# A change to a kernel

A Trainium2 kernel in raw Bass. Each change is traced through the code before it is run; then its result is given, and at the end why.

## The inputs

From the reference program:

~~~python
kernel_name = 'mk_seq_preln_d1_jaxref_r8_c4ad2c'
~~~

The reference program's inputs, by name, type and shape:

~~~text
L0_attn_x: float32 [8, 512, 128]
L0_attn_Wq: float32 [128, 16, 64]
L0_attn_bq: float32 [16, 64]
L0_attn_Wk: float32 [128, 16, 64]
L0_attn_bk: float32 [16, 64]
L0_attn_Wv: float32 [128, 16, 64]
L0_attn_bv: float32 [16, 64]
L0_attn_Wo: float32 [16, 64, 128]
L0_attn_bo: float32 [128]
L0_attn_gamma: float32 [128]
L0_attn_beta: float32 [128]
L0_ffn_router_w: float32 [64, 128]
L0_ffn_e_bias: float32 [64]
L0_ffn_Wg: float32 [64, 128, 64]
L0_ffn_Wu: float32 [64, 128, 64]
L0_ffn_Wd: float32 [64, 64, 128]
L0_ffn_SWg: float32 [128, 128]
L0_ffn_SWu: float32 [128, 128]
L0_ffn_SWd: float32 [128, 128]
~~~

## The kernel

This version passes the check below. Parts that the changes do not touch are left out, as marked.

~~~python
from contextlib import ExitStack
import concourse.bass as bass
from concourse import mybir
P = 128
F32 = mybir.dt.float32
F16 = mybir.dt.float16
BF16 = mybir.dt.bfloat16
ALU = mybir.AluOpType
ACT = mybir.ActivationFunctionType
AX = mybir.AxisListType
B, S, D = 8, 512, 128
H, K = 16, 64
HP = H // 2
PAIRS = B * HP
QT = S // P
TOK = B * S
NT = TOK // P
E, G, TOPG, TOPK = 64, 8, 4, 8
EG = E // G
EP = E // 2
TILES = EP + 1
ROUTE_SCALE = 2.5
LN_EPS, POST_EPS = 1e-5, 1e-3
ROW_SCALE = 1024.0
EXP_SHIFT = 5.0
Q1, Q2, K1, K2 = range(4)
ZQH, ZQL, ZKH, ZKL = range(4)
UNROLL = HP
FIRST, LAST = 4, 60
def layer(nc, x, Wq, bq, Wk, bk, Wv, bv, Wo, bo, gamma, beta, router_w, e_bias,
          Wg, Wu, Wd, SWg, SWu, SWd, out):
    with ExitStack() as ctx:
        def sem(name):
            return ctx.enter_context(nc.semaphore(name))
        ARENA = 53100
        arena = ctx.enter_context(nc.sbuf_tensor("arena", [P, ARENA], F32))
        top = [0]
        def take(words, at=None):
            if at is None:
                at = top[0]
                top[0] += words
                assert top[0] <= ARENA, top[0]
            return arena[:, at:at + words]
        def f16(ap):
            return ap.bitcast(F16)
        xn = take(NT * D).rearrange("p (t d) -> p t d", t=NT)
        xT_hi = f16(take(TOK // 2))
        xT_lo = f16(take(TOK // 2))
        ident = take(P)
        ident16 = f16(take(P // 2))
# ... lines 51 to 64 left out
        stack = f16(take(4 * 2 * 4 * S // 2)).rearrange("p (r h k q) -> p r h k q", r=4, h=2, k=4)
        flat = f16(take(2 * 4 * S // 2)).rearrange("p (r k q) -> p r k q", r=2, k=4)
        v_hi = f16(take(2 * QT * 2 * (K + 1) // 2)).rearrange("p (r t h c) -> p r t h c", r=2, t=QT, h=2)
# ... lines 68 to 70 left out
        num = num_flat.rearrange("p (r t h q) -> p r t h q", r=2, t=QT, h=2)
        num_hi = num_flat.bitcast(BF16).rearrange("p (r t h q w) -> p r t h q w", r=2, t=QT, h=2, w=2)
        numlo_at = top[0]
        num_lo = f16(take(2 * QT * 2 * S // 2)).rearrange("p (r t h q) -> p r t h q", r=2, t=QT, h=2)
        ctxn = take(2 * QT * P).rearrange("p (r t c) -> p r t c", r=2, t=QT)
        ctxT_hi = f16(take(2 * S // 2)).rearrange("p (r q) -> p r q", r=2)
        ctxT_lo = f16(take(2 * S // 2)).rearrange("p (r q) -> p r q", r=2)
        rmax = take(2 * QT * 2).rearrange("p (r t h) -> p r t h", r=2, t=QT)
        negmax = f16(take(2 * QT)).rearrange("p (r t h) -> p r t h", r=2, t=QT)
# ... lines 80 to 107 left out
        ysb = take(S, d_at + 10 * S)
        bank = [ctx.enter_context(nc.psum_tensor(f"bank{i}", [P, 1024], F32)) for i in range(4)]
        ps_st = [bank[0], bank[1]]
        ps_max = bank[2]
        ps_ctx = bank[3][:, 0:512]
        ps_misc = bank[3][:, 512:1024]
        ps8 = [bank[i // 2][:, (i % 2) * 512:(i % 2) * 512 + 512] for i in range(8)]
        in_x = sem("in_x")
        in_w = sem("in_w")
        in_small = sem("in_small")
        in_again = sem("in_again")
# ... lines 119 to 128 left out
        qk_proj = sem("qk_proj")
# ... lines 130 to 133 left out
        v_lo_done = sem("v_lo_done")
        stacked = [sem("stacked0"), sem("stacked1")]
        max_scores = sem("max_scores")
        max_done = sem("max_done")
        negmax_done = sem("negmax_done")
        maxrow_ps = sem("maxrow_ps")
        maxrow = sem("maxrow")
        maxrow2 = [sem("maxrow2_0"), sem("maxrow2_1")]
        scores_t = sem("scores_t")
        exp_done = sem("exp_done")
        lo_pool = sem("lo_pool")
        lo_dve = sem("lo_dve")
        ctx_ps = sem("ctx_ps")
        rden_done = sem("rden_done")
        ctx_done = sem("ctx_done")
        ctx_t = sem("ctx_t")
        ctx_hi = sem("ctx_hi")
        ctx_lo = sem("ctx_lo")
        y_ps = sem("y_ps")
        y_added = sem("y_added")
# ... lines 154 to 175 left out
        def wait(eng, s, value):
            if isinstance(value, int) and value <= 0:
                return
            eng.wait_ge(s, value)
        def upto(value, most):
            return min(value, most) if isinstance(value, int) else value
        def valid(pair, off=0):
            return not isinstance(pair, int) or 0 <= pair + off < PAIRS
        def steps(run, eng):
            for p in range(-3, FIRST):
                run(p, p % UNROLL, p // HP)
            with eng.Fori(0, (LAST - FIRST) // UNROLL) as i:
                for u in range(UNROLL):
                    run(i * UNROLL + (FIRST + u), (FIRST + u) % UNROLL, i + (FIRST + u) // HP)
            for p in range(LAST, PAIRS + 2):
                run(p, p % UNROLL, p // HP)
        def batch_of(u, batch, off):
            return (u + off) % HP, batch + (u + off) // HP
        block = ctx.enter_context(nc.Block())
        @block.sync
        def _(sp):
            xv = x.rearrange("b (t p) d -> p (b t) d", p=P)
            for c in range(4):
                n = NT // 4
                sp.dma_start(xn[:, c * n:(c + 1) * n, :], xv[:, c * n:(c + 1) * n, :]).then_inc(in_x, 16)
            sp.dma_start(raw_q, Wq.rearrange("d h k -> d (h k)")).then_inc(in_w, 16)
            sp.dma_start(raw_k, Wk.rearrange("d h k -> d (h k)")).then_inc(in_w, 16)
            sp.dma_start(raw_v, Wv.rearrange("d h k -> d (h k)")).then_inc(in_w, 16)
            sp.dma_start(raw_o.rearrange("p (n c) -> p n c", n=HP),
                         Wo.rearrange("h k d -> (h k) d").rearrange("(n p) d -> p n d", p=P)).then_inc(in_w, 16)
            with nc.allow_non_contiguous_dma(reason="small vectors"):
                for dst, src in ((bq8, bq), (bk_c, bk), (bv_c, bv)):
                    sp.dma_start(dst, src.rearrange("h k -> (h k)").rearrange("(n p) -> p n", p=P)).then_inc(in_small, 16)
                for dst, src in ((gamma_b, gamma), (beta_b, beta), (bo_b, bo), (ebias_b, e_bias)):
                    sp.dma_start(dst, src.partition_broadcast(P)).then_inc(in_small, 16)
            sp.dma_start(router_raw[0:E, :], router_w).then_inc(in_small, 16)
            def run(p, u, batch):
                t, m = p + 3, p + 1
                wait(sp, scores_t, upto(4 * p, 4 * PAIRS))
                if valid(t):
                    r, z, odd = (u + 3) % 4, (u + 3) % 2, (u + 3) % 2
                    sp.wait_ge(qk_lo, 2 * t + 2)
                    for h in range(2):
                        a = flat[h * K:(h + 1) * K, z, :, :]
                        high, low = stack[0:K, r, h, :, :], stack[K:P, r, h, :, :]
                        sp.dma_start(high[:, Q1:Q2 + 1, :], a[:, ZQH:ZQH + 1, :].broadcast_to([K, 2, S])).then_inc(stacked[odd], 16)
                        sp.dma_start(high[:, K1:K2 + 1, :], a[:, ZKH:ZKL + 1, :]).then_inc(stacked[odd], 16)
                        sp.dma_start(low[:, Q1:K1 + 1:2, :], a[:, ZQL:ZKH + 1, :]).then_inc(stacked[odd], 16)
                if valid(m):
                    r, odd = (u + 1) % 4, (u + 1) % 2
                    sp.wait_ge(maxrow, m + 1)
                    sp.dma_start(stack[K:K + 2, r, 1, Q2, :], stack[K:K + 2, r, 0, Q2, :]).then_inc(maxrow2[odd], 16)
            steps(run, sp)
            sp.wait_ge(y_added, PAIRS)
            sp.dma_start(x_again, xv).then_inc(in_again, 16)
            sp.dma_start(raw_g[:, 0, :], SWg).then_inc(in_ffn, 16)
            sp.dma_start(raw_u[:, 0, :], SWu).then_inc(in_ffn, 16)
            sp.dma_start(raw_d[:, 0, :], SWd).then_inc(in_ffn, 16)
            sp.dma_start(raw_g[:, 1:, :].rearrange("p t (e i) -> p (t e) i", e=2), Wg.rearrange("e h i -> h e i")).then_inc(in_ffn, 16)
            sp.dma_start(raw_u[:, 1:, :].rearrange("p t (e i) -> p (t e) i", e=2), Wu.rearrange("e h i -> h e i")).then_inc(in_ffn, 16)
            sp.dma_start(raw_d[:, 1:, :], Wd.rearrange("e i h -> (e i) h").rearrange("(t p) h -> p t h", p=P)).then_inc(in_ffn, 16)
            ov = out.rearrange("b (t p) d -> b p t d", p=P)
            for n in range(B):
                sp.wait_ge(out_ready, n + 1)
                sp.dma_start(ov[n], xn[:, n * QT:(n + 1) * QT, :]).then_inc(out_sent, 16)
            sp.wait_ge(out_sent, 16 * B)
        @block.gpsimd
        def _(pool):
            pool.memset(ident, 0.0).then_inc(pool_const, 1)
            pool.wait_ge(pool_const, 1)
            pool.affine_select(out=ident, in_=ident, compare_op=ALU.not_equal, fill=1.0, base=0,
# ... lines 247 to 252 left out
            pool.memset(ones, 1.0).then_inc(pool_const, 1)
            pool.memset(v_hi[:, :, :, :, K:K + 1], 1.0).then_inc(pool_const, 1)
            pool.wait_ge(pool_const, 6)
            def run(p, u, batch):
                def lo(s):
                    pool.wait_ge(exp_done, 4 * p + s + 1)
                    if s == 0:
                        wait(pool, ctx_ps, 4 * (p - 2) + 4)
                    pool.tensor_tensor(num_lo[:, u % 2, s, :, :], num[:, u % 2, s, :, :],
                                       num_hi[:, u % 2, s, :, :, 1], ALU.subtract).then_inc(lo_pool, 1)
                if valid(p):
                    for s in range(3):
                        lo(s)
# ... lines 266 to 273 left out
            def tile(t, r):
                pool.wait_ge(hid_hi_done, t + 1)
                wait(pool, down_done, t - 2)
                pool.tensor_tensor(hid_lo[:, r % 3, :], hid[:, r % 3, :], hid_hi[:, r % 3, :],
                                   ALU.subtract).then_inc(hid_lo_done, 1)
# ... lines 279 to 284 left out
        def _(act):
            n_act = [0]
            def step(ins):
                ins.then_inc(act_step, 1)
                n_act[0] += 1
            act.wait_ge(dve_step, A_VAR)
            nc.scalar.activation(stat[:, 7, :], stat[:, 6, :], ACT.Sqrt).then_inc(a_rstd, 1)
            act.wait_ge(in_w, 64)
            act.wait_ge(in_small, 8 * 16)
            step(nc.scalar.activation(wq_hi, raw_q.rearrange("p (n c) -> p n c", n=HP), ACT.Copy, scale=K ** -0.5))
            step(nc.scalar.activation(wk_hi, raw_k.rearrange("p (n c) -> p n c", n=HP), ACT.Copy))
            step(nc.scalar.activation(wv_hi, raw_v.rearrange("p (n c) -> p n c", n=HP), ACT.Copy))
            step(nc.scalar.activation(wo_hi, raw_o.rearrange("p (n c) -> p n c", n=HP), ACT.Copy))
            act.wait_ge(pool_const, 2)
            step(nc.scalar.activation(ident16, ident, ACT.Copy))
            act.wait_ge(router_t, 1)
            step(nc.scalar.activation(router_hi, ps8[6][:, 0:E], ACT.Copy))
            def hi_block(n, ready, done):
                act.wait_ge(ready, n + 1)
                nc.scalar.activation(xT_hi[:, n * S:(n + 1) * S], ps8[n % 4], ACT.Copy).then_inc(done, 1)
            for n in range(B):
                hi_block(n, tr_a, tr_a_hi)
            def run(p, u, batch):
                t = p + 3
                def hi(which, psum, n):
                    act.wait_ge(qk_proj, 2 * t + which + 1)
                    if which == 0 and (not isinstance(t, int) or t >= 2):
                        act.wait_ge(max_scores, 4 * (t - 2) + 1)
                    bias = (bq8, bk_c)[which]
                    nc.scalar.activation(flat[:, (u + 3) % 2, (ZQH, ZKH)[which], :], ps_misc, ACT.Identity,
                                         bias=bias[:, n:n + 1]).then_inc(qk_hi, 1)
                for s in range(4):
                    if valid(p):
                        act.wait_ge(scores_t, 4 * p + s + 1)
                        if s == 0:
                            wait(act, ctx_ps, 4 * (p - 2) + 4)
                        nc.scalar.activation(num[:, u % 2, s, :, :],
                                             ps_st[s % 2][:, :].rearrange("p (h q) -> p h q", h=2),
                                             ACT.Exp).then_inc(exp_done, 1)
                    if valid(p, -1):
                        h, q0 = s // 2, 2 * (s % 2)
                        act.wait_ge(rden_done, 4 * (p - 1) + s + 1)
                        if s == 0:
                            wait(act, ctx_t, p - 3 + 1)
                        for q in range(2):
                            last = nc.scalar.activation(ctxn[:, (u + 1) % 2, q0 + q, h * K:(h + 1) * K],
                                                        ps_ctx[:, q * P:q * P + K], ACT.Copy,
                                                        scale=rden[:, s % 2, q:q + 1])
                        last.then_inc(ctx_done, 1)
                    if s == 0 and valid(t):
                        hi(0, ps_misc, batch_of(u, batch, 3)[0])
                    if s == 1 and valid(t):
                        hi(1, ps_misc, batch_of(u, batch, 3)[0])
                    if s == 2 and valid(p):
                        act.wait_ge(v_proj, p + 1)
                        wait(act, ctx_ps, 4 * (p - 2) + 4)
                        nc.scalar.activation(v_hi[:, u % 2, :, :, 0:K],
                                             ps_misc.rearrange("p (t h c) -> p t h c", t=QT, h=2),
                                             ACT.Copy).then_inc(v_hi_done, 1)
                    if s == 0 and valid(p, -2):
                        act.wait_ge(ctx_t, p - 2 + 1)
                        wait(act, y_ps, p - 4 + 1)
                        nc.scalar.activation(ctxT_hi[:, u % 2, :], ps_ctx, ACT.Copy).then_inc(ctx_hi, 1)
                    if s == 2 and valid(p, 1):
                        act.wait_ge(maxrow_ps, p + 1 + 1)
                        nc.scalar.activation(stack[K:K + 2, (u + 1) % 4, 0, Q2, :], ps_ctx[K:K + 2, :],
                                             ACT.Copy).then_inc(maxrow, 1)
            steps(run, act)
            act.wait_ge(in_ffn, 6 * 16)
            act.wait_ge(dve_step, C_VAR1)
            nc.scalar.activation(stat[:, 7, :], stat[:, 6, :], ACT.Sqrt).then_inc(a_rstd, 1)
            for dst, src in ((gate_hi, raw_g), (up_hi, raw_u), (down_hi, raw_d)):
                nc.scalar.activation(dst, src, ACT.Copy).then_inc(ffn_w_hi, 1)
            act.wait_ge(dve_step, C_VAR2)
            nc.scalar.activation(stat[:, 7, :], stat[:, 6, :], ACT.Sqrt).then_inc(a_rstd, 1)
            for n in range(B):
                hi_block(n, tr_c, tr_c_hi)
            for n in range(NT * E // 512):
                act.wait_ge(logits, n + 1)
                nc.scalar.activation(scores[:, 8 * n:8 * n + 8, :], ps8[4 + n].rearrange("p (t e) -> p t e", t=8),
                                     ACT.Sigmoid).then_inc(sigm, 1)
            for n in range(NT // 4):
                act.wait_ge(coef_t, n + 1)
                nc.scalar.activation(coefT[:, n * S:(n + 1) * S], ps8[n % 4].bitcast(F16)[:, 0:S],
                                     ACT.Copy).then_inc(coef_sb, 1)
            def silu(t, r):
                act.wait_ge(g_ps, t + 1)
                wait(act, prod_done, t - 1)
                nc.scalar.activation(silu_g[:, r % 2, :], ps8[r % 2], ACT.Silu).then_inc(silu_done, 1)
            def hid_hi_tile(t, r):
                act.wait_ge(hid_done, t + 1)
                wait(act, down_done, t - 2)
                nc.scalar.activation(hid_hi[:, r % 3, :], hid[:, r % 3, :], ACT.Copy).then_inc(hid_hi_done, 1)
            last = TILES * B - 1
            silu(0, 0)
# ... lines 380 to 388 left out
        def _(dve):
            n_step = [0]
            def step(ins):
                ins.then_inc(dve_step, 1)
                n_step[0] += 1
                dve.wait_ge(dve_step, n_step[0])
            def step_no_wait(ins):
                ins.then_inc(dve_step, 1)
                n_step[0] += 1
# ... lines 398 to 414 left out
            def rstd(n):
                dve.wait_ge(a_rstd, n)
                step(nc.vector.reciprocal(stat[:, 1, :], stat[:, 7, :]))
# ... lines 418 to 429 left out
            for n in range(HP):
                step_no_wait(nc.vector.tensor_scalar(bv_rows[:, n, :], ones[:, 0:P], bv_c[:, n:n + 1], None, ALU.mult))
            for r in range(4):
                for h in range(2):
                    step_no_wait(nc.vector.tensor_scalar(stack[K:K + 2, r, h, K2, :], ones[K:K + 2, 0:S],
                                                         ident[K:K + 2, K + h:K + h + 1], ROW_SCALE,
                                                         ALU.mult, ALU.mult))
# ... lines 437 to 443 left out
            dve.wait_ge(act_step, 6)
            step_no_wait(nc.vector.tensor_tensor(router_lo, ps8[6][:, 0:E], router_hi, ALU.subtract))
            dve.wait_ge(bias_done, 1)
            step_no_wait(nc.vector.tensor_tensor(attn_bias, ps8[7][:, 0:D], bo_b, ALU.add))
            assert n_step[0] == A_DONE, n_step[0]
            def lo_block(n, ready, done):
                dve.wait_ge(ready, n + 1)
                nc.vector.tensor_tensor(xT_lo[:, n * S:(n + 1) * S], ps8[n % 4], xT_hi[:, n * S:(n + 1) * S],
                                        ALU.subtract).then_inc(done, 1)
            for n in range(B):
                lo_block(n, tr_a_hi, tr_a_lo)
            def run(p, u, batch):
                t = p + 3
                for s in range(4):
                    pair = p + 1 + (s + 2) // 4
                    q = (s + 2) % 4
                    up = u + 1 + (s + 2) // 4
                    if valid(pair):
                        dve.wait_ge(max_scores, 4 * pair + q + 1)
                        if q == 0:
                            wait(dve, negmax_done, pair - 1)
                        nc.vector.tensor_reduce(rmax[:, up % 2, q, :], ps_max[:, :].rearrange("p (h k) -> p h k", h=2),
                                                AX.X, ALU.max).then_inc(max_done, 1)
                        if q == 3:
                            dve.wait_ge(max_done, 4 * pair + 4)
                            wait(dve, maxrow_ps, pair - 1)
                            nc.vector.tensor_scalar(negmax[:, up % 2, :, :], rmax[:, up % 2, :, :], -1.0 / ROW_SCALE,
                                                    EXP_SHIFT / ROW_SCALE, ALU.mult, ALU.add).then_inc(negmax_done, 1)
                    if valid(p, -1):
                        dve.wait_ge(ctx_ps, 4 * (p - 1) + s + 1)
                        wait(dve, ctx_done, 4 * (p - 1) + s - 1)
                        nc.vector.reciprocal(rden[:, s % 2, :], ps_ctx[:, K:K + P + 1:P]).then_inc(rden_done, 1)
                    if s < 2 and valid(t):
                        n = batch_of(u, batch, 3)[0]
                        dve.wait_ge(qk_hi, 2 * t + s + 1)
                        nc.vector.scalar_tensor_tensor(out=flat[:, (u + 3) % 2, (ZQL, ZKL)[s], :], in0=ps_misc,
                                                       scalar=(bq8, bk_c)[s][:, n:n + 1],
                                                       in1=flat[:, (u + 3) % 2, (ZQH, ZKH)[s], :],
                                                       op0=ALU.add, op1=ALU.subtract).then_inc(qk_lo, 1)
                    if s == 2 and valid(p):
                        dve.wait_ge(v_hi_done, p + 1)
                        nc.vector.tensor_tensor(v_lo[:, u % 2, :, :, :],
                                                ps_misc.rearrange("p (t h c) -> p t h c", t=QT, h=2),
                                                v_hi[:, u % 2, :, :, 0:K], ALU.subtract).then_inc(v_lo_done, 1)
                    if s == 3 and valid(p):
                        dve.wait_ge(exp_done, 4 * p + 4)
                        nc.vector.tensor_tensor(num_lo[:, u % 2, 3, :, :], num[:, u % 2, 3, :, :],
                                                num_hi[:, u % 2, 3, :, :, 1], ALU.subtract).then_inc(lo_dve, 1)
                    if s == 3 and valid(p, -2):
                        _, b = batch_of(u, batch, -2)
                        dve.wait_ge(y_ps, p - 2 + 1)
                        wait(dve, y_added, p - 2)
                        dst = xn[:, bass.ds(b * QT, QT), :] if not isinstance(b, int) else xn[:, b * QT:b * QT + QT, :]
                        nc.vector.tensor_tensor(dst, ps_misc.rearrange("p (t d) -> p t d", t=QT), dst,
                                                ALU.add).then_inc(y_added, 1)
                    if s == 0 and valid(p, -2):
                        dve.wait_ge(ctx_hi, p - 2 + 1)
                        nc.vector.tensor_tensor(ctxT_lo[:, u % 2, :], ps_ctx, ctxT_hi[:, u % 2, :],
                                                ALU.subtract).then_inc(ctx_lo, 1)
            steps(run, dve)
            def all_tiles(row):
                return row.unsqueeze(1).broadcast_to([P, NT, row.shape[1]])
            stats_c = take(NT * 6, wqkv_at).rearrange("p (t k) -> p t k", k=6)
            dve.wait_ge(y_added, PAIRS)
            step(nc.vector.tensor_tensor(xn, xn, all_tiles(attn_bias), ALU.add))
            variance(xn, stats_c, POST_EPS, C_VAR1)
# ... lines 510 to 526 left out
            for n, (dst, raw, hi_) in enumerate(((gate_lo, raw_g, gate_hi), (up_lo, raw_u, up_hi), (down_lo, raw_d, down_hi))):
                dve.wait_ge(ffn_w_hi, n + 1)
                nc.vector.tensor_tensor(dst, raw, hi_, ALU.subtract).then_inc(ffn_w_lo, 2)
            dve.wait_ge(sigm, NT * E // 512)
            step(nc.vector.tensor_tensor(sfc, scores, all_tiles(ebias_b), ALU.add))
# ... lines 532 to 601 left out
            def finish(n):
                dve.wait_ge(down_done, TILES * (n + 1))
                nc.vector.tensor_copy(ysb, ps8[6]).then_inc(y_copied, 1)
                dve.wait_ge(y_back, n + 1)
                x2 = xn[:, bass.ds(n * QT, QT), :] if not isinstance(n, int) else xn[:, n * QT:(n + 1) * QT, :]
                nc.vector.tensor_tensor(x2, ps8[7].rearrange("p (t d) -> p t d", t=QT), x2,
                                        ALU.add).then_inc(out_ready, 1)
            def blocks(n, r):
                t0 = n * TILES
                with dve.Fori(0, 5) as k:
                    for i in range(6):
                        tile(k * 6 + (t0 + 3 + i), (TILES * r + 3 + i) % 6, False)
                if not (isinstance(n, int) and n == B - 1):
                    for i in range(3):
                        tile(t0 + TILES + i, (TILES * (r + 1) + i) % 6, i == 0)
                finish(n)
# ... lines 618 to 625 left out
        def _(pe):
            def mm(out_, lhsT, rhs, start, stop):
                return nc.tensor.matmul(out_, lhsT, rhs, start=start, stop=stop, skip_group_check=True)
            def product(out_, a_hi, a_lo, b_hi, b_lo, start=True, stop=True):
                mm(out_, a_hi, b_hi, start, False)
                mm(out_, a_hi, b_lo, False, False)
                return mm(out_, a_lo, b_hi, False, stop)
            pe.wait_ge(pool_const, 2)
            pe.wait_ge(in_small, 8 * 16)
            nc.tensor.transpose(ps8[6][:, 0:E], router_raw[0:E, :], ident[0:E, 0:E]).then_inc(router_t, 1)
            pe.wait_ge(in_w, 64)
            pe.wait_ge(dve_step, SMALL_READY)
# ... lines 638 to 640 left out
            def transposes(src, done, lo_done):
                for n in range(B):
                    if n >= 4:
                        pe.wait_ge(lo_done, n - 3)
                    for t in range(QT):
                        last = nc.tensor.transpose(ps8[n % 4][:, t * P:(t + 1) * P], src[:, n * QT + t, :], ident)
                    last.then_inc(done, 1)
# ... lines 648 to 651 left out
            pe.wait_ge(act_step, 6)
            def tokens(xT, b, off=0, n=S):
                return xT[:, bass.ds(b * S + off, n)] if not isinstance(b, int) else xT[:, b * S + off:b * S + off + n]
            def run(p, u, batch):
                t = p + 3
                for s in range(4):
                    if valid(p):
                        if s == 0:
                            pe.wait_ge(maxrow2[u % 2], 16 * count2(p, u, 0))
                        wait(pe, exp_done, 4 * p + s - 1)
                        ks = slice(s * P, (s + 1) * P)
                        for h in range(2):
                            o = ps_st[s % 2][:, h * S:(h + 1) * S]
                            st = stack[:, u % 4, h, :, :]
                            mm(o, st[:, K1, ks], st[:, Q1, :], True, False)
                            last = mm(o, st[0:K + 2, K2, ks], st[0:K + 2, Q2, :], False, True)
                        last.then_inc(scores_t, 1)
                    pair, q, up = p + 1 + (s + 2) // 4, (s + 2) % 4, u + 1 + (s + 2) // 4
                    if valid(pair):
                        if q == 0:
                            pe.wait_ge(stacked[up % 2], 96 * count2(p, u, 1 + (s + 2) // 4))
                        wait(pe, max_done, 4 * pair + q)
                        for h in range(2):
                            st = stack[:, up % 4, h, :, :]
                            last = mm(ps_max[:, h * S:(h + 1) * S], st[:, Q1, q * P:(q + 1) * P], st[:, K1, :], True, True)
                        last.then_inc(max_scores, 1)
                    if valid(p, -1):
                        h, q0, o = s // 2, 2 * (s % 2), (u + 1) % 2
                        wait(pe, ctx_done, 4 * (p - 1) + s)
                        if s == 0:
                            pe.wait_ge(lo_pool, 3 * (p - 1) + 3)
                            pe.wait_ge(lo_dve, p)
                            pe.wait_ge(v_lo_done, p)
                        if s == 1:
                            wait(pe, ctx_lo, p - 2 + 1)
                        if s == 3:
                            wait(pe, maxrow, upto(p + 1 + 1, PAIRS))
                        for q in range(2):
                            qs = slice((q0 + q) * P, (q0 + q + 1) * P)
                            for k in range(QT):
                                c = ps_ctx[:, q * P:q * P + K + 1]
                                mm(c, num_hi[:, o, k, h, qs, 1], v_hi[:, o, k, h, :], k == 0, False)
                                mm(c[:, 0:K], num_hi[:, o, k, h, qs, 1], v_lo[:, o, k, h, :], False, False)
                                last = mm(c, num_lo[:, o, k, h, qs], v_hi[:, o, k, h, :], False, k == QT - 1)
                        last.then_inc(ctx_ps, 1)
                    if s < 2 and valid(t):
                        n, b = batch_of(u, batch, 3)
                        w_hi, w_lo = ((wq_hi, wq_lo), (wk_hi, wk_lo))[s]
                        if s == 0:
                            wait(pe, y_added, p - 3 + 1)
                            if isinstance(t, int):
                                wait(pe, qk_lo, 2 * t)
                                wait(pe, v_lo_done, p)
                        else:
                            pe.wait_ge(qk_lo, 2 * t + 1)
                        product(ps_misc, w_hi[:, n, :], w_lo[:, n, :], tokens(xT_hi, b), tokens(xT_lo, b)).then_inc(qk_proj, 1)
                    if s == 2 and valid(p):
                        n, b = batch_of(u, batch, 0)
                        pe.wait_ge(qk_lo, upto(2 * t + 2, 2 * PAIRS))
                        wait(pe, y_added, p - 3 + 1)
                        for k in range(QT):
                            last = product(ps_misc[:, k * P:(k + 1) * P], tokens(xT_hi, b, k * P, P), tokens(xT_lo, b, k * P, P),
                                           wv_hi[:, n, :], wv_lo[:, n, :])
                        last.then_inc(v_proj, 1)
                    if s == 3 and valid(p, -2):
                        n, _ = batch_of(u, batch, -2)
                        pe.wait_ge(ctx_lo, p - 2 + 1)
                        pe.wait_ge(v_lo_done, upto(p + 1, PAIRS))
                        wait(pe, y_added, p - 3 + 1)
                        for k in range(QT):
                            ks = slice(k * P, (k + 1) * P)
                            last = product(ps_misc[:, ks], ctxT_hi[:, u % 2, ks], ctxT_lo[:, u % 2, ks],
                                           wo_hi[:, n, :], wo_lo[:, n, :])
                        last.then_inc(y_ps, 1)
                    if s == 0 and valid(p, -2):
                        wait(pe, ctx_done, upto(4 * (p - 1) + 1, 4 * PAIRS))
                        for k in range(QT):
                            last = nc.tensor.transpose(ps_ctx[:, k * P:(k + 1) * P], ctxn[:, u % 2, k, :], ident)
                        last.then_inc(ctx_t, 1)
                    if s == 2 and valid(p, 1):
                        wait(pe, ctx_done, upto(4 * (p - 1) + 3, 4 * PAIRS))
                        pe.wait_ge(negmax_done, p + 1 + 1)
                        for k in range(QT):
                            last = mm(ps_ctx[K:K + 2, k * P:(k + 1) * P], negmax[:, (u + 1) % 2, k, :], ident16, True, True)
                        last.then_inc(maxrow_ps, 1)
            c_static = [0]
            loop_i = [None]
            def count2(p, u, off):
                if isinstance(p, int):
                    return (p + off) // 2 + 1
                return loop_i[0] * (UNROLL // 2) + ((c_static[0] + off) // 2 + 1)
            for p in range(-3, FIRST):
                run(p, p % UNROLL, p // HP)
            with pe.Fori(0, (LAST - FIRST) // UNROLL) as i:
                loop_i[0] = i
                for n in range(UNROLL):
                    c_static[0] = FIRST + n
                    run(i * UNROLL + (FIRST + n), (FIRST + n) % UNROLL, i + (FIRST + n) // HP)
            for p in range(LAST, PAIRS + 2):
                run(p, p % UNROLL, p // HP)
            pe.wait_ge(dve_step, XF_READY)
            transposes(xf, tr_c, tr_c_lo)
            for t in range(NT):
# ... lines 755 to 772 left out
            def weights(w, k):
                return w[:, k, :] if isinstance(k, int) else w[:, bass.ds(k, 1), :].rearrange("p o n -> p (o n)")
            def gate_up(t, r, k, b):
                wait(pe, silu_done, t - 1)
                product(ps8[r % 2], weights(gate_hi, k), weights(gate_lo, k), tokens(xT_hi, b), tokens(xT_lo, b)).then_inc(g_ps, 1)
                wait(pe, hid_done, t - 1)
                last = product(ps8[2 + r % 2], weights(up_hi, k), weights(up_lo, k), tokens(xT_hi, b), tokens(xT_lo, b))
                if not (isinstance(k, int) and k == 0):
                    s = (sel[:, k - 1, :, :] if isinstance(k, int) else sel[:, bass.ds(k - 1, 1), :, :].rearrange("p o h m -> p (o h m)"))
                    if isinstance(k, int):
                        s = s.rearrange("p h m -> p (h m)")
                    last = mm(ps8[4 + r % 2], s, tokens(coefT, b), True, True)
                last.then_inc(uc_ps, 1)
            def down(t, r, k):
                pe.wait_ge(hid_lo_done, t + 1)
                first = isinstance(k, int) and k == 0
                product(ps8[6], weights(down_hi, k), weights(down_lo, k), hid_hi[:, r % 3, :], hid_lo[:, r % 3, :],
                        start=first, stop=isinstance(k, int) and k == TILES - 1).then_inc(down_done, 1)
# ... lines 791 to 816 left out
_VAR = NT + 7
A_VAR = _VAR
XN_READY = A_VAR + 1 + NT
SMALL_READY = XN_READY + 1 + HP + 8
A_DONE = SMALL_READY + 6
C_VAR1 = A_DONE + 1 + _VAR
C_VAR2 = C_VAR1 + 1 + NT + 3 + _VAR
XF_READY = C_VAR2 + 1 + NT
COEF_READY = XF_READY + 12 + 7 + 2 * NT + 9
_INS = ["x", "Wq", "bq", "Wk", "bk", "Wv", "bv", "Wo", "bo", "gamma", "beta"]
_FFN = ["router_w", "e_bias", "Wg", "Wu", "Wd", "SWg", "SWu", "SWd"]
def kernel(**inputs):
# ... lines 829 to 833 left out
    for name in ["L0_attn_" + n for n in _INS] + ["L0_ffn_" + n for n in _FFN]:
        a = np.ascontiguousarray(inputs[name])
        arrays[f"in_{name}"] = a
        args.append(nc.dram_tensor(f"in_{name}", a.shape, mybir.dt.from_np(a.dtype), kind="ExternalInput").ap())
    out = nc.dram_tensor("out_0", (B, S, D), F32, kind="ExternalOutput").ap()
# ... lines 839 to 842 left out
~~~

## The check

Each version is built for the chip and then run in the instruction-level simulator with its race detector on. The run must end, and the outputs must be finite and agree with the reference within bounds. A version can fail by a data race, a semaphore race, a deadlock, NaN or inf, wrong values, a read of memory that it has not written, or a refusal by the build. The simulator fills memory that was never written with NaN and refuses most reads of bytes that still belong to an earlier tile.

## Change 1, to the kernel above

~~~diff
--- before.py
+++ after.py
@@ -108,10 +108,11 @@
         ysb = take(S, d_at + 10 * S)
         bank = [ctx.enter_context(nc.psum_tensor(f"bank{i}", [P, 1024], F32)) for i in range(4)]
         ps_st = [bank[0], bank[1]]
-        ps_max = bank[2]
-        ps_ctx = bank[3][:, 0:512]
-        ps_misc = bank[3][:, 512:1024]
         ps8 = [bank[i // 2][:, (i % 2) * 512:(i % 2) * 512 + 512] for i in range(8)]
+        ps_max = ps8[4]
+        ps_ctx = ps8[5]
+        ps_proj = ps8[6]
+        ps_turn = ps8[7]
         in_x = sem("in_x")
         in_w = sem("in_w")
         in_small = sem("in_small")
@@ -138,7 +139,6 @@
         negmax_done = sem("negmax_done")
         maxrow_ps = sem("maxrow_ps")
         maxrow = sem("maxrow")
-        maxrow2 = [sem("maxrow2_0"), sem("maxrow2_1")]
         scores_t = sem("scores_t")
         exp_done = sem("exp_done")
         lo_pool = sem("lo_pool")
@@ -210,9 +210,9 @@
                     sp.dma_start(dst, src.partition_broadcast(P)).then_inc(in_small, 16)
             sp.dma_start(router_raw[0:E, :], router_w).then_inc(in_small, 16)
             def run(p, u, batch):
-                t, m = p + 3, p + 1
-                wait(sp, scores_t, upto(4 * p, 4 * PAIRS))
+                t = p + 3
                 if valid(t):
+                    wait(sp, scores_t, 4 * p)
                     r, z, odd = (u + 3) % 4, (u + 3) % 2, (u + 3) % 2
                     sp.wait_ge(qk_lo, 2 * t + 2)
                     for h in range(2):
@@ -221,10 +221,6 @@
                         sp.dma_start(high[:, Q1:Q2 + 1, :], a[:, ZQH:ZQH + 1, :].broadcast_to([K, 2, S])).then_inc(stacked[odd], 16)
                         sp.dma_start(high[:, K1:K2 + 1, :], a[:, ZKH:ZKL + 1, :]).then_inc(stacked[odd], 16)
                         sp.dma_start(low[:, Q1:K1 + 1:2, :], a[:, ZQL:ZKH + 1, :]).then_inc(stacked[odd], 16)
-                if valid(m):
-                    r, odd = (u + 1) % 4, (u + 1) % 2
-                    sp.wait_ge(maxrow, m + 1)
-                    sp.dma_start(stack[K:K + 2, r, 1, Q2, :], stack[K:K + 2, r, 0, Q2, :]).then_inc(maxrow2[odd], 16)
             steps(run, sp)
             sp.wait_ge(y_added, PAIRS)
             sp.dma_start(x_again, xv).then_inc(in_again, 16)
@@ -306,12 +302,12 @@
                 hi_block(n, tr_a, tr_a_hi)
             def run(p, u, batch):
                 t = p + 3
-                def hi(which, psum, n):
+                def hi(which, n):
                     act.wait_ge(qk_proj, 2 * t + which + 1)
                     if which == 0 and (not isinstance(t, int) or t >= 2):
-                        act.wait_ge(max_scores, 4 * (t - 2) + 1)
+                        act.wait_ge(max_scores, 8 * (t - 2) + 1)
                     bias = (bq8, bk_c)[which]
-                    nc.scalar.activation(flat[:, (u + 3) % 2, (ZQH, ZKH)[which], :], ps_misc, ACT.Identity,
+                    nc.scalar.activation(flat[:, (u + 3) % 2, (ZQH, ZKH)[which], :], ps_proj, ACT.Identity,
                                          bias=bias[:, n:n + 1]).then_inc(qk_hi, 1)
                 for s in range(4):
                     if valid(p):
@@ -332,22 +328,23 @@
                                                         scale=rden[:, s % 2, q:q + 1])
                         last.then_inc(ctx_done, 1)
                     if s == 0 and valid(t):
-                        hi(0, ps_misc, batch_of(u, batch, 3)[0])
+                        hi(0, batch_of(u, batch, 3)[0])
                     if s == 1 and valid(t):
-                        hi(1, ps_misc, batch_of(u, batch, 3)[0])
+                        hi(1, batch_of(u, batch, 3)[0])
                     if s == 2 and valid(p):
                         act.wait_ge(v_proj, p + 1)
                         wait(act, ctx_ps, 4 * (p - 2) + 4)
                         nc.scalar.activation(v_hi[:, u % 2, :, :, 0:K],
-                                             ps_misc.rearrange("p (t h c) -> p t h c", t=QT, h=2),
+                                             ps_proj.rearrange("p (t h c) -> p t h c", t=QT, h=2),
                                              ACT.Copy).then_inc(v_hi_done, 1)
                     if s == 0 and valid(p, -2):
                         act.wait_ge(ctx_t, p - 2 + 1)
                         wait(act, y_ps, p - 4 + 1)
-                        nc.scalar.activation(ctxT_hi[:, u % 2, :], ps_ctx, ACT.Copy).then_inc(ctx_hi, 1)
+                        nc.scalar.activation(ctxT_hi[:, u % 2, :], ps_turn, ACT.Copy).then_inc(ctx_hi, 1)
                     if s == 2 and valid(p, 1):
                         act.wait_ge(maxrow_ps, p + 1 + 1)
-                        nc.scalar.activation(stack[K:K + 2, (u + 1) % 4, 0, Q2, :], ps_ctx[K:K + 2, :],
+                        nc.scalar.activation(stack[K:K + 2, (u + 1) % 4, :, Q2, :],
+                                             ps_turn[K:K + 2, :].unsqueeze(1).broadcast_to([2, 2, S]),
                                              ACT.Copy).then_inc(maxrow, 1)
             steps(run, act)
             act.wait_ge(in_ffn, 6 * 16)
@@ -454,52 +451,53 @@
                 lo_block(n, tr_a_hi, tr_a_lo)
             def run(p, u, batch):
                 t = p + 3
+                def row_max(s, h):
+                    pair, q, up = p + 1 + (s + 2) // 4, (s + 2) % 4, u + 1 + (s + 2) // 4
+                    if not valid(pair):
+                        return
+                    dve.wait_ge(max_scores, 8 * pair + 2 * q + h + 1)
+                    if q == 0 and h == 0:
+                        wait(dve, negmax_done, pair - 1)
+                    nc.vector.tensor_reduce(rmax[:, up % 2, q, h:h + 1], ps_max, AX.X, ALU.max).then_inc(max_done, 1)
+                    if q == 3 and h == 1:
+                        dve.wait_ge(max_done, 8 * pair + 8)
+                        wait(dve, maxrow_ps, pair - 1)
+                        nc.vector.tensor_scalar(negmax[:, up % 2, :, :], rmax[:, up % 2, :, :], -1.0 / ROW_SCALE,
+                                                EXP_SHIFT / ROW_SCALE, ALU.mult, ALU.add).then_inc(negmax_done, 1)
                 for s in range(4):
-                    pair = p + 1 + (s + 2) // 4
-                    q = (s + 2) % 4
-                    up = u + 1 + (s + 2) // 4
-                    if valid(pair):
-                        dve.wait_ge(max_scores, 4 * pair + q + 1)
-                        if q == 0:
-                            wait(dve, negmax_done, pair - 1)
-                        nc.vector.tensor_reduce(rmax[:, up % 2, q, :], ps_max[:, :].rearrange("p (h k) -> p h k", h=2),
-                                                AX.X, ALU.max).then_inc(max_done, 1)
-                        if q == 3:
-                            dve.wait_ge(max_done, 4 * pair + 4)
-                            wait(dve, maxrow_ps, pair - 1)
-                            nc.vector.tensor_scalar(negmax[:, up % 2, :, :], rmax[:, up % 2, :, :], -1.0 / ROW_SCALE,
-                                                    EXP_SHIFT / ROW_SCALE, ALU.mult, ALU.add).then_inc(negmax_done, 1)
+                    row_max(s, 0)
                     if valid(p, -1):
                         dve.wait_ge(ctx_ps, 4 * (p - 1) + s + 1)
                         wait(dve, ctx_done, 4 * (p - 1) + s - 1)
                         nc.vector.reciprocal(rden[:, s % 2, :], ps_ctx[:, K:K + P + 1:P]).then_inc(rden_done, 1)
+                    if s == 3 and valid(p):
+                        dve.wait_ge(exp_done, 4 * p + 4)
+                        nc.vector.tensor_tensor(num_lo[:, u % 2, 3, :, :], num[:, u % 2, 3, :, :],
+                                                num_hi[:, u % 2, 3, :, :, 1], ALU.subtract).then_inc(lo_dve, 1)
+                    row_max(s, 1)
                     if s < 2 and valid(t):
                         n = batch_of(u, batch, 3)[0]
                         dve.wait_ge(qk_hi, 2 * t + s + 1)
-                        nc.vector.scalar_tensor_tensor(out=flat[:, (u + 3) % 2, (ZQL, ZKL)[s], :], in0=ps_misc,
+                        nc.vector.scalar_tensor_tensor(out=flat[:, (u + 3) % 2, (ZQL, ZKL)[s], :], in0=ps_proj,
                                                        scalar=(bq8, bk_c)[s][:, n:n + 1],
                                                        in1=flat[:, (u + 3) % 2, (ZQH, ZKH)[s], :],
                                                        op0=ALU.add, op1=ALU.subtract).then_inc(qk_lo, 1)
                     if s == 2 and valid(p):
                         dve.wait_ge(v_hi_done, p + 1)
                         nc.vector.tensor_tensor(v_lo[:, u % 2, :, :, :],
-                                                ps_misc.rearrange("p (t h c) -> p t h c", t=QT, h=2),
+                                                ps_proj.rearrange("p (t h c) -> p t h c", t=QT, h=2),
                                                 v_hi[:, u % 2, :, :, 0:K], ALU.subtract).then_inc(v_lo_done, 1)
-                    if s == 3 and valid(p):
-                        dve.wait_ge(exp_done, 4 * p + 4)
-                        nc.vector.tensor_tensor(num_lo[:, u % 2, 3, :, :], num[:, u % 2, 3, :, :],
-                                                num_hi[:, u % 2, 3, :, :, 1], ALU.subtract).then_inc(lo_dve, 1)
+                    if s == 0 and valid(p, -2):
+                        dve.wait_ge(ctx_hi, p - 2 + 1)
+                        nc.vector.tensor_tensor(ctxT_lo[:, u % 2, :], ps_turn, ctxT_hi[:, u % 2, :],
+                                                ALU.subtract).then_inc(ctx_lo, 1)
                     if s == 3 and valid(p, -2):
                         _, b = batch_of(u, batch, -2)
                         dve.wait_ge(y_ps, p - 2 + 1)
                         wait(dve, y_added, p - 2)
                         dst = xn[:, bass.ds(b * QT, QT), :] if not isinstance(b, int) else xn[:, b * QT:b * QT + QT, :]
-                        nc.vector.tensor_tensor(dst, ps_misc.rearrange("p (t d) -> p t d", t=QT), dst,
+                        nc.vector.tensor_tensor(dst, ps_turn.rearrange("p (t d) -> p t d", t=QT), dst,
                                                 ALU.add).then_inc(y_added, 1)
-                    if s == 0 and valid(p, -2):
-                        dve.wait_ge(ctx_hi, p - 2 + 1)
-                        nc.vector.tensor_tensor(ctxT_lo[:, u % 2, :], ps_ctx, ctxT_hi[:, u % 2, :],
-                                                ALU.subtract).then_inc(ctx_lo, 1)
             steps(run, dve)
             def all_tiles(row):
                 return row.unsqueeze(1).broadcast_to([P, NT, row.shape[1]])
@@ -654,10 +652,20 @@
                 return xT[:, bass.ds(b * S + off, n)] if not isinstance(b, int) else xT[:, b * S + off:b * S + off + n]
             def run(p, u, batch):
                 t = p + 3
+                def query_tile(s, h):
+                    pair, q, up = p + 1 + (s + 2) // 4, (s + 2) % 4, u + 1 + (s + 2) // 4
+                    if not valid(pair):
+                        return
+                    if q == 0 and h == 0:
+                        half = (p + 2) // 2 if isinstance(p, int) else batch * (HP // 2) + (u + 2) // 2
+                        pe.wait_ge(stacked[up % 2], 96 * (half + 1))
+                    wait(pe, max_done, 8 * pair + 2 * q + h)
+                    st = stack[:, up % 4, h, :, :]
+                    mm(ps_max, st[:, Q1, q * P:(q + 1) * P], st[:, K1, :], True, True).then_inc(max_scores, 1)
                 for s in range(4):
                     if valid(p):
                         if s == 0:
-                            pe.wait_ge(maxrow2[u % 2], 16 * count2(p, u, 0))
+                            pe.wait_ge(maxrow, p + 1)
                         wait(pe, exp_done, 4 * p + s - 1)
                         ks = slice(s * P, (s + 1) * P)
                         for h in range(2):
@@ -666,89 +674,66 @@
                             mm(o, st[:, K1, ks], st[:, Q1, :], True, False)
                             last = mm(o, st[0:K + 2, K2, ks], st[0:K + 2, Q2, :], False, True)
                         last.then_inc(scores_t, 1)
-                    pair, q, up = p + 1 + (s + 2) // 4, (s + 2) % 4, u + 1 + (s + 2) // 4
-                    if valid(pair):
-                        if q == 0:
-                            pe.wait_ge(stacked[up % 2], 96 * count2(p, u, 1 + (s + 2) // 4))
-                        wait(pe, max_done, 4 * pair + q)
-                        for h in range(2):
-                            st = stack[:, up % 4, h, :, :]
-                            last = mm(ps_max[:, h * S:(h + 1) * S], st[:, Q1, q * P:(q + 1) * P], st[:, K1, :], True, True)
-                        last.then_inc(max_scores, 1)
+                    query_tile(s, 0)
                     if valid(p, -1):
                         h, q0, o = s // 2, 2 * (s % 2), (u + 1) % 2
                         wait(pe, ctx_done, 4 * (p - 1) + s)
                         if s == 0:
+                            pe.wait_ge(v_lo_done, p)
                             pe.wait_ge(lo_pool, 3 * (p - 1) + 3)
-                            pe.wait_ge(lo_dve, p)
-                            pe.wait_ge(v_lo_done, p)
-                        if s == 1:
-                            wait(pe, ctx_lo, p - 2 + 1)
-                        if s == 3:
-                            wait(pe, maxrow, upto(p + 1 + 1, PAIRS))
-                        for q in range(2):
-                            qs = slice((q0 + q) * P, (q0 + q + 1) * P)
-                            for k in range(QT):
+                        for k in range(QT):
+                            if s == 0 and k == QT - 1:
+                                pe.wait_ge(lo_dve, p)
+                            for q in range(2):
+                                qs = slice((q0 + q) * P, (q0 + q + 1) * P)
                                 c = ps_ctx[:, q * P:q * P + K + 1]
-                                mm(c, num_hi[:, o, k, h, qs, 1], v_hi[:, o, k, h, :], k == 0, False)
+                                mm(c, num_hi[:, o, k, h, qs, 1], v_hi[:, o, k, h, :], k == 0 and q == 0, False)
                                 mm(c[:, 0:K], num_hi[:, o, k, h, qs, 1], v_lo[:, o, k, h, :], False, False)
                                 last = mm(c, num_lo[:, o, k, h, qs], v_hi[:, o, k, h, :], False, k == QT - 1)
                         last.then_inc(ctx_ps, 1)
+                    query_tile(s, 1)
                     if s < 2 and valid(t):
                         n, b = batch_of(u, batch, 3)
                         w_hi, w_lo = ((wq_hi, wq_lo), (wk_hi, wk_lo))[s]
                         if s == 0:
-                            wait(pe, y_added, p - 3 + 1)
+                            wait(pe, v_lo_done, p)
                             if isinstance(t, int):
                                 wait(pe, qk_lo, 2 * t)
-                                wait(pe, v_lo_done, p)
                         else:
                             pe.wait_ge(qk_lo, 2 * t + 1)
-                        product(ps_misc, w_hi[:, n, :], w_lo[:, n, :], tokens(xT_hi, b), tokens(xT_lo, b)).then_inc(qk_proj, 1)
+                        product(ps_proj, w_hi[:, n, :], w_lo[:, n, :], tokens(xT_hi, b), tokens(xT_lo, b)).then_inc(qk_proj, 1)
                     if s == 2 and valid(p):
                         n, b = batch_of(u, batch, 0)
                         pe.wait_ge(qk_lo, upto(2 * t + 2, 2 * PAIRS))
-                        wait(pe, y_added, p - 3 + 1)
                         for k in range(QT):
-                            last = product(ps_misc[:, k * P:(k + 1) * P], tokens(xT_hi, b, k * P, P), tokens(xT_lo, b, k * P, P),
+                            last = product(ps_proj[:, k * P:(k + 1) * P], tokens(xT_hi, b, k * P, P), tokens(xT_lo, b, k * P, P),
                                            wv_hi[:, n, :], wv_lo[:, n, :])
                         last.then_inc(v_proj, 1)
+                    if s == 0 and valid(p, -2):
+                        wait(pe, y_added, p - 2)
+                        if isinstance(p, int):
+                            wait(pe, maxrow, upto(p + 1, PAIRS))
+                        for k in range(QT):
+                            last = nc.tensor.transpose(ps_turn[:, k * P:(k + 1) * P], ctxn[:, u % 2, k, :], ident)
+                        last.then_inc(ctx_t, 1)
+                    if s == 2 and valid(p, 1):
+                        wait(pe, ctx_lo, p - 2 + 1)
+                        if isinstance(p, int):
+                            wait(pe, maxrow, p + 1)
+                        pe.wait_ge(negmax_done, p + 1 + 1)
+                        for k in range(QT):
+                            last = mm(ps_turn[K:K + 2, k * P:(k + 1) * P], negmax[:, (u + 1) % 2, k, :], ident16, True, True)
+                        last.then_inc(maxrow_ps, 1)
                     if s == 3 and valid(p, -2):
                         n, _ = batch_of(u, batch, -2)
                         pe.wait_ge(ctx_lo, p - 2 + 1)
-                        pe.wait_ge(v_lo_done, upto(p + 1, PAIRS))
-                        wait(pe, y_added, p - 3 + 1)
+                        pe.wait_ge(maxrow, upto(p + 1 + 1, PAIRS))
                         for k in range(QT):
                             ks = slice(k * P, (k + 1) * P)
-                            last = product(ps_misc[:, ks], ctxT_hi[:, u % 2, ks], ctxT_lo[:, u % 2, ks],
+                            last = product(ps_turn[:, ks], ctxT_hi[:, u % 2, ks], ctxT_lo[:, u % 2, ks],
                                            wo_hi[:, n, :], wo_lo[:, n, :])
                         last.then_inc(y_ps, 1)
-                    if s == 0 and valid(p, -2):
-                        wait(pe, ctx_done, upto(4 * (p - 1) + 1, 4 * PAIRS))
-                        for k in range(QT):
-                            last = nc.tensor.transpose(ps_ctx[:, k * P:(k + 1) * P], ctxn[:, u % 2, k, :], ident)
-                        last.then_inc(ctx_t, 1)
-                    if s == 2 and valid(p, 1):
-                        wait(pe, ctx_done, upto(4 * (p - 1) + 3, 4 * PAIRS))
-                        pe.wait_ge(negmax_done, p + 1 + 1)
-                        for k in range(QT):
-                            last = mm(ps_ctx[K:K + 2, k * P:(k + 1) * P], negmax[:, (u + 1) % 2, k, :], ident16, True, True)
-                        last.then_inc(maxrow_ps, 1)
-            c_static = [0]
-            loop_i = [None]
-            def count2(p, u, off):
-                if isinstance(p, int):
-                    return (p + off) // 2 + 1
-                return loop_i[0] * (UNROLL // 2) + ((c_static[0] + off) // 2 + 1)
-            for p in range(-3, FIRST):
-                run(p, p % UNROLL, p // HP)
-            with pe.Fori(0, (LAST - FIRST) // UNROLL) as i:
-                loop_i[0] = i
-                for n in range(UNROLL):
-                    c_static[0] = FIRST + n
-                    run(i * UNROLL + (FIRST + n), (FIRST + n) % UNROLL, i + (FIRST + n) // HP)
-            for p in range(LAST, PAIRS + 2):
-                run(p, p % UNROLL, p // HP)
+            steps(run, pe)
             pe.wait_ge(dve_step, XF_READY)
             transposes(xf, tr_c, tr_c_lo)
             for t in range(NT):
~~~

### Trace

1. Hunks in order.
 - PSUM names: `ps_max = ps8[4]`, `ps_ctx = ps8[5]`, `ps_proj = ps8[6]`, `ps_turn = ps8[7]`, each one 2 KiB bank. The old `ps_max` filled banks 4 and 5, and the old ctx and misc were 6 and 7.
 - `maxrow2` and its SP copy go; the SP `scores_t` wait moves under `valid(t)`.
 - ACT: `hi` waits on `8 * (t - 2) + 1` and reads `ps_proj`; ctxT reads `ps_turn`; the maxrow copy writes both `h` rows from a broadcast.
 - DVE: `row_max` per head (8 per pair); the `num_lo` quarter and ctxT_lo move.
 - PE: `query_tile` per head with a new `half`; scores wait on `maxrow`; ctx loops have k outside q and one start flag; waits of the transposes, maxrow, V and y blocks are changed; `count2` goes and `steps(run, pe)` comes.

2. Maxrow copy. Output `stack[K:K + 2, (u + 1) % 4, :, Q2, :]` is [2, 2, 512]; the input broadcasts with step 0 on a later dim, from partition 64 of PSUM. It writes F16 to SBUF, which ACT may do. K2 holds ROW_SCALE on row K+h only, so each head picks its own row. The last readers of that slot are the scores of pair p-3; ACT has waited `scores_t` 4p+3 in the same s. The DMAs touch Q2 only on partitions 0 to 63. PE waits `maxrow` p+1, which counts pairs 0..p. Closed.

3. SP. At p, slot (p+3)%4 last held pair p-1, and `scores_t` 4p covers pairs 0..p-1. Query tiles of pair p-1 precede its scores on PE, where matmuls complete in program order. For p above 60 nothing is loaded, and the later `y_added` PAIRS wait covers the tail.

4. `half`. Pair p+2 starts at s=2. At p=-2: half 0, wait 96. At p=4 (u=4, batch 0): 3, wait 384, pair 6 being the fourth even pair. At p=8 (u=0, batch 1): 4+1=5, equal to (8+2)//2. Last, p=61: 31, wait 3072. The parity of u+2 equals that of p+2. `hi` for t waits on max_scores 8(t-2)+1, a tile that PE issues only after `stacked` for t-2, so `flat` is free and two loads never share an in-flight count.

5. Bank 4. Tile n = 8*pair+2q+h waits `max_done` n; DVE waits `max_scores` n+1. Pair 0: 0 is skipped, then 1, 2, and so on. The `rmax` to `negmax` read waits 8*pair+8, all eight reductions. Reuse of `rmax` waits `negmax_done` pair-1, and reuse of `negmax` waits `maxrow_ps` pair-1. These match the two-slot buffers.

6. ctx start flag. At k=0, q=0 the start clears the has_written bits of all of bank 5. The Trainium skill's PSUM page states that a matmul without first_mm overwrites where the bit is clear, so q=1 at k=0 overwrites columns 128..192, and later k adds. The two groups use disjoint columns and there is no second start. Each c writes its hi and lo products in order. Values are right.

7. Bank 6 (`ps_proj`). The Q product waits `v_lo_done` p, thus V of p-1 has been read; for integer p also `qk_lo` 2t. K waits `qk_lo` 2t+1. V waits 2t+2. In p = 61, 62, 63 no Q product runs between V products; does V(62) wait for the read of V(61)? The ctx block at s=0 waits `v_lo_done` p = 62, which closes it. First use at p=-3: the router reads of ps8[6] by DVE stand before its `tr_a_lo` blocks, for which PE waited in `transposes` (n >= 4).

8. Bank 7 (`ps_turn`). Order per p: transposes of p-2, maxrow of p+1, y of p-2. Transposes wait `y_added` p-2 (pairs 0..p-3). Maxrow waits `ctx_lo` p-1. y waits `maxrow` p+2, capped at 64. In p=2, with no earlier y, the integer branch waits `maxrow` 3. In the loop the y of the previous trip has waited for `maxrow` p+1. The bank is ordered on all trips.

9. The transposes also read SBUF `ctxn[:, u % 2, k, :]`, written by ACT. The old line `wait(pe, ctx_done, upto(4 * (p - 1) + 1, 4 * PAIRS))` is gone. Which line now orders the read? All of pair p-2 means `ctx_done` 4(p-1). The ctx block's `wait(pe, ctx_done, 4 * (p - 1) + s)` at s=0 gives exactly that: p=2 gives 4, p=30 gives 116, p=64 gives 252 for pairs 0..62. But it stands under `valid(p, -1)`.

10. p=65, the last trip of `range(LAST, PAIRS + 2)`. `valid(65, -1)` tests 64 < 64, false, so the ctx block and its wait are skipped. `valid(65, -2)` tests 63, true, so the transposes run for pair 63 and need `ctx_done` 256. The last PE wait on it was at p=64, s=3: 4*63+3 = 255. Missing is the 256th, ACT's p=64 s=3 pair of activations, writing `ctxn[:, 1, 2:4, 64:128]`; the transposes at u=1 read `ctxn[:, 1, k, :]`, k=0..3. The same bytes are touched.

11. Does a remaining wait imply the 256th? At p=65, before the transposes, PE has `y_added` 63 and `maxrow` 64. `maxrow` 64 comes from ACT at p=62, earlier. `y_added` 63 is DVE's add of y(62) at p=64, s=3. On DVE it follows the reciprocal that raises `rden_done` to 256, but that reciprocal is what ACT waits for, so it precedes the write and says nothing of its end. DVE's own `ctx_done` wait there is 252+3-1 = 254. PE's y(62) waits `ctx_lo` 63 and `maxrow` 64. Scores, query tile and products are all invalid at p=65. No chain reaches the 256th increment: ACT's write and PE's read are unordered.

12. Does anything stop earlier? Cycle check at s=3: PE scores need exp s=1; query tile 0 needs earlier reductions; ctx needs ACT s=2. DVE runs reduction, reciprocal, `num_lo`, reduction, y, each with producers earlier on PE or ACT. At s=2, maxrow needs `negmax` from DVE s=1 and `ctx_lo` from s=0. The printed waits form no cycle. `num_lo` quarter 3, now earlier on DVE, still follows the reciprocal that waited for ctx of pair p-1, so its old reader is done. Left-out lines 638 to 640 and 648 to 651 are not judged.

13. Weighing: indices, bank reuse and accumulation hold on every trip, and operands look legal. The unordered `ctxn` access at p=65 exists on every schedule as a missing dependency. The y matmuls and the DVE add probably give ACT time to finish, so values might come out right, yet nothing orders them and the race detector should report it. Forecast: a data race on `ctxn` for the last pair.

Verdict before the run: it fails with a data race (chance of passing: 7 in 100).

### Result

The version failed with a data race.

~~~text
RaceCondition: Single-core race (core 0)
READ(arena) without proper synchronization with prior op WRITE(arena) which is Activation instruction #1101, but this READ is only synchronized with Activation instructions through #1100.
Prior Instruction I-1387 : ACT Activation wait:S[rden_done]>=256 out=[dt.float32@arena_set+50400:[[53100, 128], [1, 64]]] in=[dt.float32@bank2_set+512:[[1024, 128], [1, 64]], 0, dt.float32@arena_set+51642:[[53100, 128], [1, 1]], 0] func=ActivationFunctionType.Copy 
Current Instruction I-7061 :  PE Matmult out=[dt.float32@bank3_set+768:[[1024, 128], [1, 128]]] in=[dt.float32@arena_set+8192:[[53100, 128], [1, 128]], dt.float32@arena_set+50336:[[53100, 128], [1, 128]]] start_tensor_calc=True stop_tensor_calc=True is_transpose=True tile_size=(128, 128) tile_position=(0, 0) 
~~~

## Trying a fix

Steps 10 and 11 found it: activation #1101, waiting `rden_done` 256, writes `ctxn` at 50400; the PE transpose I-7061 reads 128 words from 50336, synchronized only through #1100. The transposes need their own `ctx_done` wait, because the ctx block's wait is skipped at p=65.

~~~diff
--- before.py
+++ after.py
@@ -711,4 +711,5 @@
                         last.then_inc(v_proj, 1)
                     if s == 0 and valid(p, -2):
+                        wait(pe, ctx_done, 4 * (p - 1))
                         wait(pe, y_added, p - 2)
                         if isinstance(p, int):
~~~

At p=65 the new wait asks for 256, the last `ctx_done` increment, so every `ctxn` write precedes the transposes. On earlier trips it repeats the count that the ctx block waited for at s=0. ACT's last pair needs only the reciprocal and ctx products of p=64, so no cycle arises. The later reuse of bank 5 is ordered too. A fault hidden after this read remains possible, but the printed waits show none. Chance of passing: 93 in 100.

The patched version passed the check.

The run confirms that the race is gone and that none appeared later in the simulator; the patched version was not run on a chip. The patch cures the fault and gives up nothing of the change: up to p=64 the count is already met. The forecast's "ACT's last pair needs only the reciprocal and ctx products of p=64" is false: at s=0 of p=64 ACT also waits `ctx_t` 62 and 63 and `y_ps` 61. PE raises all three before p=65, so no cycle follows.

## Why change 1 failed

The removed `wait(pe, ctx_done, upto(4 * (p - 1) + 1, 4 * PAIRS))` protected this read: at p=65 it gave min(257, 256) = 256. The rule comes from the code and the message; the Trainium skill's overview says that engines run independently and that unsynchronised access to the same memory is a real hazard. A chip could therefore read stale `ctxn`. Whether DVE's add hides it was not run.

The trace in hindsight. Steps 9 to 11 decided it; steps 9 and 10 hold, and so does the conclusion of step 11. Step 11's remark that the products are all invalid at p=65 is false for one of them: y's `product` for pair 63 still runs there under `valid(p, -2)`, but after the transposes, so it orders nothing for them. Step 12 set lines 638 to 640 and 648 to 651 aside without guessing. Step 13's "probably give ACT time" is a timing guess that no run shows.

To carry over. When a wait is removed because another block's wait on the same engine implies it, compare the validity guards of both blocks and compute the counts on every trip where the reader runs, the first and the drain trips included, since the covering block may be skipped there.
